# A change to a kernel

A Trainium2 kernel in raw Bass. Each change is traced through the code before it is run; then its result is given, and at the end why.

## The inputs

From the reference program:

~~~python
kernel_name = 'mk_conv_preact_d4_conv_nchw512_r2_907f02'
~~~

The reference program's inputs, by name, type and shape:

~~~text
x: float32 [16, 256, 32, 32]
L0_conv_w: float32 [256, 256]
L0_conv_bias: float32 [256]
L1_conv_w_v: float32 [32, 32, 8]
L1_conv_w1: float32 [16, 32, 8]
L1_conv_gn_gamma: float32 [128]
L1_conv_gn_beta: float32 [128]
L1_conv_w2: float32 [18, 16]
L1_conv_b2: float32 [18]
L2_conv_dw_w: float32 [256, 1, 3, 3]
L2_conv_dw_b: float32 [256]
L2_conv_bn1_g: float32 [256]
L2_conv_bn1_b: float32 [256]
L2_conv_bn1_m: float32 [256]
L2_conv_bn1_v: float32 [256]
L2_conv_pw_w: float32 [256, 256, 1, 1]
L2_conv_pw_b: float32 [256]
L2_conv_bn2_g: float32 [256]
L2_conv_bn2_b: float32 [256]
L2_conv_bn2_m: float32 [256]
L2_conv_bn2_v: float32 [256]
L3_conv_dw_w: float32 [256, 1, 3, 3]
L3_conv_dw_b: float32 [256]
L3_conv_ln_g: float32 [256]
L3_conv_ln_b: float32 [256]
L3_conv_off_w: float32 [256, 288]
L3_conv_off_b: float32 [288]
L3_conv_mask_w: float32 [256, 144]
L3_conv_mask_b: float32 [144]
L3_conv_in_w: float32 [256, 256]
L3_conv_in_b: float32 [256]
L3_conv_out_w: float32 [256, 256]
L3_conv_out_b: float32 [256]
~~~

## The kernel

This version passes the check below. Parts that the changes do not touch are left out, as marked.

~~~python
from contextlib import ExitStack
from itertools import accumulate, count
import concourse.bass as bass
import numpy as np
from concourse import mybir
F32 = mybir.dt.float32
I32 = mybir.dt.int32
ALU = mybir.AluOpType
ACT = mybir.ActivationFunctionType
AX = mybir.AxisListType
P = 128
B, C, H, W = 16, 256, 32, 32
K = C // P
N = H * W
HALF = N // 2
HR = H // 2
TILES = N // P
# ... lines 18 to 20 left out
TAPS = 9
G = 16
CG = C // G
OM = G * 3 * TAPS
TG = TILES * G
REACH = 3
E = 2 * REACH + 1
R = REACH + 1
D = 2 * R + 1
# ... lines 30 to 35 left out
HG = JB * G
QROWS = H // 4
Q = QROWS * W
XB, XP = 2, 16
YI, YB = 4, 8
QB = QROWS // YI
REACHED = YI + 2 * R
RUN = G * YI
RUNS = REACHED * RUN
SPAN = REACHED * BW
# ... lines 46 to 51 stand in the diff
SAVED = 3
POINTS = TAPS * TG
TOP = 16
UNSET = 1000
FAR = 4096
LEAD = 3
END = 1 << 30
STEP = {"gn0": -LEAD, "L0": 3}
for _name, _after, _steps in (("L1", "L0", 16), ("dyn", "L1", 9), ("L2", "dyn", 11), ("pw", "L2", 9), ("L3", "pw", 4),
                              ("ln", "L3", 11), ("om", "ln", 5), ("sparse", "om", 8), ("end", "sparse", 4)):
# ... lines 62 to 70 stand in the diff
FIRST_BAND_AT = STEP["om"] + 6
SAMPLE_AT = [STEP["L1"] + 1.1, STEP["L2"] + 2, STEP["L3"] + 2, STEP["om"] + 5]
SECOND_AT = [STEP["L1"] + 6.5, STEP["L2"] + 3, STEP["L3"] + 3, STEP["om"] + 6]
EVICT_AT = [(STEP["L1"] + 3.5, STEP["L1"] + 8.3), (STEP["L2"] + 3.1, STEP["L2"] + 4.5), (STEP["L3"] + 3.1, STEP["L3"] + 5.2),
            (STEP["om"] + 5.6, STEP["om"] + 8)]
PROJECT_AT = [STEP["dyn"] + 1.5, STEP["L2"] + 5.5, STEP["L3"] + 5.6, STEP["om"] + 8.5]
RESULT_AT = [STEP["dyn"] + 3.1, STEP["pw"], STEP["ln"] - 1, STEP["end"]]
POINTERS_AT, PLACES_AT, VALUES_AT, TURNED_AT, MIXED_AT = (STEP["L0"] + i for i in (1.5, 4.5, 8.5, 9.5, 11.5))
def merged(*streams):
    at = [next(stream, END) for stream in streams]
# ... lines 81 to 83 left out
        at[i] = next(streams[i], END)
def weave(*streams):
    at = [next(stream, END) for stream in streams]
    while min(at) < END:
        i = at.index(min(at))
        at[i] = next(streams[i], END)
COLS = {}
_at = 0
# ... lines 92 to 98 stand in the diff
WTS = {}
_at = 0
for _name, _n in (("w0", C), ("wv", C), ("w1", P), ("pw", C), ("in_w", C), ("om_w", OM), ("out_w", C)):
    WTS[_name] = (_at, _n)
# ... lines 103 to 105 left out
_at = 0
for _name, _n in (("ident", P), ("group8", P), ("mean256", P), ("code", TG), ("tap_code", TAPS), ("earlier", P), ("pixel_code", Q), ("place", TOP), ("ones", TOP), ("group_code", G), ("floor_scale", 5), ("table_at", 3),
                  ("row_at", 2), ("step_scale", 2), ("step_shift", 2), ("partition", TOP), ("minus_e", E),
                  ("half", 2), ("eps", 1)):
# ... lines 110 to 116 stand in the diff
            return ctx.enter_context(nc.sbuf_tensor(name, shape, dt))
        def sem(name):
            return ctx.enter_context(nc.semaphore(name))
        def dram(name, shape):
            return nc.dram_tensor(name, shape, F32, kind="Internal").ap()
        img_dram = dram("img_dram", [B, PADH, PADW, C])
        taps_dram = dram("taps_dram", [2, YB, REACHED, ROW])
        om_dram = dram("om_dram", [B, 3, P, POINTS])
        om_now = [dram(f"om_now_{i}", [3, P, POINTS]) for i in range(2)]
        keys_dram = dram("keys_dram", [B, P, POINTS])
# ... lines 127 to 140 stand in the diff
        om = sb("om", [P, 3, TAPS, TG])
        hatx = sb("hatx", [P, E, TAPS, HG])
        haty = sb("haty", [P, E, TAPS, HG])
        spread = sb("spread", [P, 2, 3, E, HG])
        partial = sb("partial", [P, 3 * E * HG + RING * RUNS])
        band = sb("band", [P, QB, JB, SLOTS, G, YI])
        near = sb("near", [P, JB, C])
# ... lines 148 to 154 left out
        small = sb("small", [P, 64])
# ... lines 156 to 160 left out
        zeros = sb("zeros", [P, P])
# ... lines 162 to 169 left out
        acc = work[:, 0:K * N].rearrange("p (k n) -> p k n", k=K)
# ... lines 171 to 188 left out
        def col(name, i=0, n=1):
            return cols[:, COLS[name][0] + i:COLS[name][0] + i + n]
        def wt(name, k, a=0, n=None):
# ... lines 192 to 197 stand in the diff
        s_zero = sem("s_border_zeroed")
        s_zeroed_dram = sem("s_dram_zeroed")
        s_vset = sem("s_vector_setup")
# ... lines 201 to 207 left out
        s_norm = sem("s_normed")
        s_q = sem("s_q_psum")
# ... lines 210 to 219 left out
        s_t1 = sem("s_t_psum")
        s_tsc = sem("s_t_scale")
        s_tr = sem("s_t_relu")
# ... lines 223 to 239 stand in the diff
        s_dw3 = sem("s_depthwise3_done")
        s_mean = sem("s_ln_mean_psum")
        s_cent = sem("s_ln_centered")
# ... lines 243 to 261 left out
        s_omd = sem("s_offsets_and_mask_in_dram")
# ... lines 263 to 292 left out
        s_s = sem("s_sampled_psum")
        s_samp = sem("s_sampled_sbuf")
        s_chunk = sem("s_x_and_sparse_quarter_loaded")
# ... lines 296 to 302 stand in the diff
        def bank(b, n=512, at=0):
# ... lines 304 to 309 stand in the diff
            if value > 0:
                eng.wait_ge(semaphore, value)
        def slot_of(n):
            return n % SAVED, n // SAVED + 1
        ticks = count()
        def wait_apart(eng, semaphore, value):
            eng.wait_ge(semaphore, value)
            if eng is nc.gpsimd:
# ... lines 318 to 330 left out
        def _(sp):
            def load_x(f):
                if f > 0:
                    slot, uses = slot_of(f - 1)
                    sp.wait_ge(s_xmidw[slot], uses * 16)
                sp.dma_start(x[:, :, :], x_in[bass.ds(f, 1)].rearrange("o (k p) n -> p (o k) n", p=P))\
                    .then_inc(s_x, 16)
            load_x(0)
            sp.dma_start(cst[:, :], consts_in).then_inc(s_load, 16)
            sp.dma_start(cols[:, :], cols_in).then_inc(s_load, 16)
            sp.dma_start(rows[:, :], rows_in).then_inc(s_load, 16)
# ... lines 342 to 347 stand in the diff
            flat = img_dram.rearrange("s y x c -> (s y x c)").rearrange("(p n) -> p n", p=P)
            total = B * PIXELS * C // P
            fills = 0
            for a in range(0, total, width):
                n = min(width, total - a)
                sp.dma_start(flat[:, a:a + n], blank[:, 0:n]).then_inc(s_zeroed_dram, 16)
                fills += 1
            flat = taps_dram.rearrange("s b r n -> (s b r n)").rearrange("(p n) -> p n", p=P)
            total = 2 * YB * REACHED * ROW // P
            for a in range(0, total, width):
                n = min(width, total - a)
                sp.dma_start(flat[:, a:a + n], blank[:, 0:n]).then_inc(s_zeroed_dram, 16)
                fills += 1
            def load_band(n, quarter):
                wait(sp, s_s, 2 * (4 * n + quarter))
# ... lines 363 to 371 left out
            def side(f):
                yield STEP["L3"] + 1
                slot, uses = slot_of(f)
                sp.wait_ge(s_xmid, f + 1)
                sp.dma_start(xmid_dram[slot], xflat).then_inc(s_xmidw[slot], 16)
                yield STEP["L3"] + 8
                if f == 0:
                    sp.wait_ge(s_zeroed_dram, 16 * fills)
                for t in range(TILES):
                    if t % 2 == 0:
                        yield STEP["L3"] + 8 + t // 2
                    sp.wait_ge(s_xprs, f * TILES + t + 1)
# ... lines 384 to 388 left out
                sp.wait_ge(s_keys, f + 1)
                sp.dma_start(keys_dram[f], keys[:, :]).then_inc(s_omd, 16)
                for c in range(3):
                    table = mout[:, :] if c == 2 else om[:, c, :, :].rearrange("p m a -> p (m a)")
                    sp.dma_start(om_now[f % 2][c], table).then_inc(s_omd, 16)
                    sp.dma_start(om_dram[f, c], table).then_inc(s_omd, 16)
            def taps(n):
                yield STEP["gn0"]
                wait(sp, s_bl, PHASE_LOADS * 4 * (n - 1))
                for u in range(UNITS):
                    yield SUM_AT[u] + 0.4
                    half, dx = u // D, u % D - R
                    r = (n * UNITS + u) % RING
                    sp.wait_ge(s_wrow, n * UNITS + u + 1)
                    first, last = max(0, -dx - half * XP), min(XP, W - dx - half * XP)
                    seen = half * XP + first + dx
                    for b in range(YB):
                        to = taps_dram[n % 2, b]
                        cells = bass.AP(to.tensor, to.offset + seen // BW * BLOCK + seen % BW * CELL + (seen % BW - dx + R) * RUN,
                                        [[CELL + RUN, last - first], [ROW, REACHED], [1, RUN]])
                        sp.dma_start(cells, ring[b * XP + first:b * XP + last, r, :].rearrange("p (r c) -> p r c", r=REACHED))\
                            .then_inc(s_w2[r], 16)
                yield FIRST_BAND_AT
                for r in range(RING):
                    sp.wait_ge(s_w2[r], 16 * YB * ROWS_A_SLOT * (n + 1))
                slot, uses = slot_of(n)
                sp.wait_ge(s_imgw[slot], uses * 16 * TILES)
                load_band(n, 0)
            def sample(n):
                slot, uses = slot_of(n)
                for quarter in range(4):
# ... lines 420 to 422 left out
                    wait(sp, s_stored, 16 * k)
                    sp.wait_ge(s_xmidw[slot], uses * 16)
# ... lines 425 to 430 left out
                    sp.wait_ge(s_res, k + 1)
# ... lines 432 to 434 left out
            sp.wait_ge(s_stored, batches * 4 * 16)
            sp.wait_ge(s_more, 1)
        @block.tensor
        def _(pe):
            pe.wait_ge(s_load, 16 * N_LOAD)
            pe.wait_ge(s_zero, 6)
            def group_stats(stat, c):
                pe.wait_ge(s_gstat, stat)
                pe.matmul(bank(7, c), cst_("group8"), small[:, 0:c], start=True, stop=True).then_inc(s_gsum, 1)
            def product(b, w, t, signal):
                for k in range(K):
                    mm = pe.matmul(bank(b), w(k), t(k), start=(k == 0), stop=(k == K - 1))
                mm.then_inc(signal, 1)
            def half_of(t3, h):
                return lambda k: t3[:, k, h * HALF:(h + 1) * HALF]
            def side(f):
# ... lines 451 to 459 stand in the diff
                    for t in (2 * j, 2 * j + 1):
                        for k in range(K):
                            mm = pe.transpose(bank(4 + j, P, (t % 2) * C + k * P), q[:, k, t * P:(t + 1) * P], ident)
                    mm.then_inc(s_qt, 1)
                yield STEP["L0"] + 6
                pe.wait_ge(s_qta, f * 4 + 4)
                for k in range(K):
                    for t in range(TILES):
                        mm = pe.matmul(bank(4, C, k * C), qT[:, t, k * P:(k + 1) * P], qT[:, t, :],
# ... lines 469 to 471 left out
                mm.then_inc(s_sc, 1)
                yield STEP["L0"] + 11
                pe.wait_ge(s_e, f * 2 + 2)
                for d in range(K):
                    for k in range(K):
                        mm = pe.transpose(bank(5, P, d * C + k * P), e[:, k, d * P:(d + 1) * P], ident)
                mm.then_inc(s_et, 1)
                yield STEP["L0"] + 13
                pe.wait_ge(s_ets, f + 1)
                for j in range(4):
                    product(4 + j, lambda d: et[:, d, j // 2 * P:(j // 2 + 1) * P], half_of(q, j % 2), s_att)
                    yield STEP["L0"] + 14 + j // 2
# ... lines 484 to 502 stand in the diff
                    half, tap, h = i // (2 * TAPS), i // 2 % TAPS, i % 2
                    if i >= 4:
                        pe.wait_ge(s_wu, f * 2 * K * TAPS + i - 3)
                    pe.matmul(bank(4 + i % 4), w2x[:, half, tap, :], tr[:, h * HALF:(h + 1) * HALF],
                              start=True, stop=True).then_inc(s_w, 1)
                    if i % 4 == 3:
# ... lines 509 to 534 stand in the diff
                pe.wait_ge(s_sq, f * 2 + 2)
                for h in range(2):
                    product(4 + h, lambda k: cst_("mean256"), half_of(acc, h), s_lvar)
                yield STEP["om"]
                pe.wait_ge(s_gelu, f * 2 + 2)
                for t in range(TILES):
                    if t >= 4:
                        pe.wait_ge(s_oms, f * TILES + t - 3)
                    for k in range(K):
                        mm = pe.matmul(bank(4 + t % 4, OM), acc[:, k, t * P:(t + 1) * P], wt("om_w", k),
                                       start=(k == 0), stop=(k == K - 1))
                    mm.then_inc(s_om, 1)
                    yield STEP["om"] + (t + 1) // 2
                yield STEP["sparse"] + 1
                wait(pe, s_res, 4 * (f - 2) + 3)
# ... lines 550 to 555 stand in the diff
            def point_list(way, turn):
                pe.wait_ge(s_ranked[way], turn + 1)
                for j in range(TOP):
                    mm = pe.matmul(bank(2, 2, 8), ranked[:, j, :], tops[:, :, j], start=(j == 0), stop=(j == TOP - 1))
                mm.then_inc(s_list[way], 1)
            def turn_values(way, turn):
                pe.wait_ge(s_val[way], turn + 1)
                for k in range(K):
                    mm = pe.transpose(bank(3, FOUND, k * FOUND), value[:, k * P:(k + 1) * P], ident)
                mm.then_inc(s_vt[way], 1)
            def mix_values(way, turn):
                pe.wait_ge(s_vts[way], turn + 1)
                for k in range(K):
                    mm = pe.matmul(bank(2, C, 256), valueT[:, k, :], wt("out_w", k), start=(k == 0), stop=(k == K - 1))
                mm.then_inc(s_u[way], 1)
# ... lines 571 to 577 left out
            def rows_of_weights(n):
                for u in range(UNITS):
# ... lines 580 to 582 left out
                    wait(pe, s_wrow, at)
                    parts = spread[:, at % 2, :, :, :].rearrange("p j e a -> p j (e a)")
                    inner = (D - 2) * HG
                    pe.matmul(bank(1, inner), ident, parts[:, 1, :], start=True, stop=False)
                    pe.matmul(bank(1, inner - HG), ident, parts[:, 0, HG:E * HG], start=False, stop=False)
                    pe.matmul(bank(1, inner - HG, HG), ident, parts[:, 2, 0:inner - HG], start=False, stop=True).then_inc(s_sum, 1)
            def taps(n):
                yield from merged(far_points(n), rows_of_weights(n))
            def sample(n):
                for quarter in range(4):
                    at = 4 * n + quarter
                    for part in range(2):
                        yield (SAMPLE_AT, SECOND_AT)[part][quarter]
                        wait(pe, s_samp, 2 * at + part)
# ... lines 597 to 601 left out
                        for c in range(2):
                            for j in range(JB):
                                a, z = R if j == 0 else 0, SLOTS - R if j == JB - 1 else SLOTS
                                for s in range(4):
# ... lines 606 to 608 left out
                                    mm = pe.matmul(o, near[:, j, g * CG:(g + 1) * CG], band[:, :, j, a:z, g, :],
                                                   start=(c == 0 and j == 0), stop=(j == JB - 1), skip_group_check=True)
                        mm.then_inc(s_s, 1)
# ... lines 612 to 614 left out
                    wait(pe, s_res, at - 1)
                    for half in range(2):
# ... lines 617 to 619 left out
                        mm = pe.matmul(o, mixed[:, n % 2, half * P:(half + 1) * P], onehot[:, :], start=False, stop=True)
                    mm.then_inc(s_o, 1)
            run(side, taps, sample)
            pe.wait_ge(s_total, batches)
            pe.wait_ge(s_res, 4 * batches)
            pe.matmul(bank(2, batches), cst_("mean256")[0:1, :], more_row[0:1, :], start=True, stop=True).then_inc(s_totals, 1)
            pe.wait_ge(s_runs, 2)
            first = pe.value_load(runs_i[0:1, 0:1], min_val=0, max_val=1 << 20)
            end = pe.value_load(runs_i[0:1, 1:2], min_val=0, max_val=1 << 20)
            with pe.Fori(first, end) as it:
# ... lines 630 to 635 left out
                for k in range(K):
                    for h in range(2):
                        if k:
                            pe.wait_ge(s_new, it * 2 * K + h + 1)
                        pe.matmul(bank(2 + h), value[:, k * P:(k + 1) * P], more_at[:, h * HALF:(h + 1) * HALF],
                                  start=True, stop=True).then_inc(s_part, 1)
        @block.vector
# ... lines 643 to 649 stand in the diff
            vec.memset(red[:, :], 0.0).then_inc(s_zero, 1)
            vec.memset(ring, 0.0).then_inc(s_zero, 1)
            ve.wait_ge(s_zero, 7)
            ve.wait_ge(s_load, 16 * N_LOAD)
            for i, bn in enumerate(("bn1", "bn2")):
                vec.tensor_scalar(col(bn + "_v", 0, K), col(bn + "_v", 0, K), BN_EPS, None, ALU.add)\
# ... lines 656 to 672 left out
            ve.wait_ge(s_zero, 6)
            chain, weights_chain = [0], [0]
            def link(ins):
                chain[0] += 1
                ins.then_inc(s_v, 1)
                ve.wait_ge(s_v, chain[0])
            def build(ins):
                weights_chain[0] += 1
                ins.then_inc(s_wb, 1)
                return weights_chain[0]
            def side(f):
                def moments(src, c, stat, start):
                    for k in range(c):
                        for h in range(2):
                            last = vec.bn_stats(stats[:, k, h, :], src(k, h))
                    link(last)
                    for k in range(c):
                        last = vec.bn_aggr(small[:, 2 * k:2 * k + 2], stats[:, k, :, :].rearrange("p a b -> p (a b)"))
# ... lines 691 to 693 left out
                    vec.tensor_tensor(var, var, small[:, 8:8 + c], ALU.add).then_inc(s_gstat, 1)
                    yield start + 2
                    ve.wait_ge(s_gsum, stat)
                    link(vec.tensor_copy(small[:, 12:12 + 2 * c], bank(7, 2 * c)))
                    mean, msq = small[:, 12:12 + 2 * c:2], small[:, 13:12 + 2 * c:2]
                    vec.tensor_scalar(small[:, 52:52 + c], mean, -1.0, None, ALU.mult)
                    link(vec.tensor_tensor(small[:, 20:20 + c], mean, mean, ALU.mult))
                    link(vec.tensor_tensor(small[:, 24:24 + c], msq, small[:, 20:20 + c], ALU.subtract))
                    vec.tensor_scalar(small[:, 24:24 + c], small[:, 24:24 + c], GN_EPS, None, ALU.add)\
# ... lines 703 to 722 stand in the diff
                yield STEP["L0"] + 10
                ve.wait_ge(s_sc, f + 1)
                vec.tensor_reduce(small[:, 32:34], bank(4).rearrange("p (m d) -> p m d", m=K), AX.X, ALU.max,
# ... lines 726 to 728 left out
                link(vec.reciprocal(small[:, 36:38], small[:, 34:36]))
                for j in range(4):
# ... lines 731 to 733 left out
                    last = vec.scalar_tensor_tensor(out=o, in0=bank(4 + j), scalar=small[:, 36 + j // 2:37 + j // 2],
                                                    in1=o, op0=ALU.mult, op1=ALU.add)
                last.then_inc(s_x1, 1)
# ... lines 737 to 740 left out
                ve.wait_ge(s_t1, f * 2 + 2)
# ... lines 742 to 746 left out
                vec.tensor_tensor(small[:, 41:42], col("t_beta"), small[:, 42:43], ALU.subtract).then_inc(s_tsc, 1)
# ... lines 748 to 751 left out
                for i in range(K * TAPS * 2):
                    half, tap, h = i // (2 * TAPS), i // 2 % TAPS, i % 2
                    if i % 4 == 0:
                        yield STEP["dyn"] + i // 4 + 1
                    wait(ve, s_v, summed)
# ... lines 757 to 763 left out
                    if h == 1 and tap > 0:
                        ve.wait_ge(s_wu, f * 2 * K * TAPS + i + 1)
                        o = acc[:, half, :]
                        chain[0] += 1
                        summed = chain[0]
                        vec.tensor_tensor(o, o, work[:, 3 * N:4 * N], ALU.add).then_inc(s_v, 1)
                yield STEP["dyn"] + 10
                ve.wait_ge(s_v, summed)
# ... lines 772 to 782 stand in the diff
                for k in range(K):
                    vec.tensor_scalar(pwm[:, k, :], wt("pw", k), small[:, 46 + k:47 + k], None, ALU.mult)\
                        .then_inc(s_pwm, 1)
                yield STEP["pw"] + 3
                ve.wait_ge(s_h2, f * 4 + 4)
                for k in range(K):
                    last = vec.tensor_reduce(small[:, 48 + k:49 + k], acc[:, k, :], AX.X, ALU.max)
                link(last)
                link(vec.tensor_scalar(small[:, 50:52], small[:, 48:50], PW_THRESH, None, ALU.is_ge))
                for k in range(K):
                    last = vec.scalar_tensor_tensor(out=x[:, k, :], in0=acc[:, k, :], scalar=small[:, 50 + k:51 + k],
                                                    in1=x[:, k, :], op0=ALU.mult, op1=ALU.add)
                last.then_inc(s_xmid, 1)
# ... lines 796 to 808 stand in the diff
                ve.wait_ge(s_mean, f * 2 + 2)
                for k in range(K):
                    for h in range(2):
                        o = q[:, k, h * HALF:(h + 1) * HALF]
                        last = vec.tensor_tensor(o, o, bank(4 + h), ALU.subtract)
                    last.then_inc(s_cent, 1)
                yield STEP["ln"] + 4
# ... lines 816 to 819 left out
                wait(ve, s_hx, 2 * f)
                wait(ve, s_hy, 2 * f)
                for t in range(TILES):
                    yield STEP["om"] + (t + 1) // 2
                    ve.wait_ge(s_om, f * TILES + t + 1)
                    at = t * G
                    vec.tensor_tensor(om[:, :, :, at:at + G].rearrange("p c m g -> p (c m) g"),
                                      bank(4 + t % 4, OM).rearrange("p (c g) -> p c g", g=G),
                                      rows[:, C:C + OM].rearrange("p (c g) -> p c g", g=G), ALU.add).then_inc(s_oms, 1)
                yield STEP["om"] + 5
                ve.wait_ge(s_oms, f * TILES + TILES)
# ... lines 831 to 844 left out
                wait(ve, s_omd, f * 112)
# ... lines 846 to 850 left out
                vec.tensor_tensor(mask, mask, mout[:, :], ALU.subtract).then_inc(s_keys, 1)
# ... lines 852 to 857 left out
            tap, cell, across, block, side_of = (floored[:, i:i + 1] for i in range(5))
# ... lines 859 to 862 left out
            turn, image, old_limit, offset = (rs[:, i:i + 1] for i in range(124, 128))
# ... lines 864 to 913 left out
            def pixels_at(way, turn, then):
# ... lines 915 to 924 left out
                inner, outer = cornerw[:, 2:4], cornerw[:, 0:2]
# ... lines 926 to 987 left out
            def rows_of_weights(n):
                for u in range(UNITS):
                    yield BUILD_AT[u]
                    half, dx = u // D, u % D - R
# ... lines 992 to 1013 left out
            def taps(n):
                yield from merged(far_points(n), rows_of_weights(n))
            def sample(n):
                for quarter in range(4):
# ... lines 1018 to 1025 left out
                    for half in range(2):
                        last = vec.scalar_tensor_tensor(out=res[:, half, :], in0=bank(2 + quarter % 2, Q, half * Q),
# ... lines 1028 to 1038 left out
            first = ve.value_load(runs_i[0:1, 0:1], min_val=0, max_val=1 << 20)
            end = ve.value_load(runs_i[0:1, 1:2], min_val=0, max_val=1 << 20)
            link(vec.tensor_copy(small[:, 60:61], cst_("eps")))
            with ve.Fori(first, end) as it:
# ... lines 1043 to 1072 left out
                for quarter in range(4):
                    last = vec.tensor_scalar(more_at[:, quarter * Q:(quarter + 1) * Q], cst_("pixel_code"), float(quarter * Q), lin,
                                             ALU.add, ALU.is_equal)
                last.then_inc(s_onehot, 1)
                keep_turned(1, it)
                ve.wait_ge(s_u[1], it + 1)
                vec.tensor_copy(value, bank(2, C, 256)).then_inc(s_us[1], 1)
# ... lines 1080 to 1090 left out
        def _(ac):
            act = nc.scalar
            ac.wait_ge(s_load, 16 * N_LOAD)
            ac.wait_ge(s_vset, 12)
            absolutes = [0]
            def hats(n, half):
                wait(ac, s_wb, n * BUILT[-1] + (BUILT[D - 1] if half else 0))
                for c, hat, signal in ((0, hatx, s_hx), (1, haty, s_hy)):
                    for i in range(E):
                        absolutes[0] += 1
                        act.activation(hat[:, i, :, :], om[:, c, :, half * HG:(half + 1) * HG], ACT.Abs,
                                       bias=cst_("minus_e")[:, i:i + 1]).then_inc(s_a, 1)
                    ac.wait_ge(s_a, absolutes[0])
                    flat = hat[:, :, :, :].rearrange("p e m a -> p (e m a)")
                    act.activation(flat, flat, ACT.Relu, bias=1.0, scale=-1.0).then_inc(signal, 1)
            def side(f):
# ... lines 1107 to 1121 stand in the diff
                    ac.wait_ge(s_q, f * 4 + j + 1)
                    act.activation(q[:, j // 2, j % 2 * HALF:(j % 2 + 1) * HALF], bank(4 + j), ACT.Identity,
                                   bias=col("q_bias", j // 2)).then_inc(s_qs, 1)
                yield STEP["L0"] + 5
                for j in range(4):
                    ac.wait_ge(s_qt, f * 4 + j + 1)
                    act.activation(qT[:, 2 * j:2 * j + 2, :].rearrange("p t c -> p (t c)"), bank(4 + j), ACT.Copy)\
                        .then_inc(s_qta, 1)
                yield STEP["L0"] + 10
                ac.wait_ge(s_mx, f + 1)
                for k in range(K):
                    act.activation(e[:, k, :], bank(4, C, k * C), ACT.Exp, bias=small[:, 32 + k:33 + k],
                                   accum_out=small[:, 34 + k:35 + k]).then_inc(s_e, 1)
                yield STEP["L0"] + 12
                ac.wait_ge(s_et, f + 1)
                act.activation(et[:, :, :].rearrange("p k n -> p (k n)"), bank(5), ACT.Copy).then_inc(s_ets, 1)
                yield from group_norm(1, STEP["L1"])
                yield STEP["L1"] + 6
                ac.wait_ge(s_xvz, f + 1)
                def keep_xv(j, b):
                    ac.wait_ge(s_xv, f * 4 + j + 1)
                    act.activation(rows_of(xvp, j // 2, j % 2), bank(b).rearrange("p (h w) -> p h w", w=W),
                                   ACT.Copy).then_inc(s_xvs, 1)
# ... lines 1145 to 1149 left out
                ac.wait_ge(s_tsc, f + 1)
                act.activation(tr, ps[:, 4:6, :].rearrange("p b n -> p (b n)"), ACT.Relu, bias=small[:, 41:42],
                               scale=small[:, 40:41]).then_inc(s_tr, 1)
# ... lines 1153 to 1176 stand in the diff
                yield STEP["ln"] + 3
                for h in range(2):
                    ac.wait_ge(s_lvar, f * 2 + h + 1)
                    act.activation(tr[:, h * HALF:(h + 1) * HALF], bank(4 + h), ACT.Sqrt, bias=cst_("eps"))\
                        .then_inc(s_sd, 1)
                yield STEP["ln"] + 4
                for k in range(K):
                    ac.wait_ge(s_xhat, f * 2 + k + 1)
                    for xb in range(XB):
                        last = act.activation(acc[:, k, xb * HALF:(xb + 1) * HALF].rearrange("p (i b x) -> p b i x", i=YI, b=YB),
                                              q[:, k, :].rearrange("p (b i c x) -> p b i c x", b=YB, i=YI, c=XB)[:, :, :, xb, :],
                                              ACT.Gelu, bias=col("ln_b", k), scale=col("ln_g", k))
                    last.then_inc(s_gelu, 1)
                yield STEP["om"] + 6
                wait(ac, s_omd, f * 112)
                ac.wait_ge(s_msub, f + 1)
                mask = om[:, 2, :, :].rearrange("p m a -> p (m a)")
                act.activation(mask, mask, ACT.Exp).then_inc(s_mexp, 1)
                for c, o in enumerate((mout, keys)):
                    act.activation(o[:, :], om[:, c, :, :].rearrange("p m a -> p (m a)"), ACT.Abs).then_inc(s_abs, 1)
                yield STEP["om"] + 7
                ac.wait_ge(s_keys, f + 1)
                act.activation(qx[:, POINTS:2 * POINTS], keys[:, :], ACT.Sign, accum_out=runs[:, 0:1]).then_inc(s_counted, 1)
# ... lines 1200 to 1204 left out
            def rows_of_weights(n):
                for u in range(UNITS):
# ... lines 1207 to 1209 left out
                    wait(ac, s_w2[r], 16 * YB * (at // RING))
                    ac.wait_ge(s_sum, at + 1)
# ... lines 1212 to 1216 left out
                    act.activation(bass.AP(o.tensor, o.offset + RUN, [list(o.ap[0]), [RUN, D - 2]] + skew),
                                   bank(1, (D - 2) * HG).rearrange("p (d i g) -> p d i g", d=D - 2, i=YI), ACT.Copy).then_inc(s_wrow, 1)
            def taps(n):
                yield from merged(second_hats(n), rows_of_weights(n))
# ... lines 1221 to 1231 left out
        def _(po):
# ... lines 1233 to 1282 left out
            def taps(n):
                slot, uses = slot_of(n)
                yield POINTERS_AT
                po.wait_ge(s_omd, (n + 1) * 112)
                po.wait_ge(s_ptr[0], n + 1)
                gather_table(om_now[n % 2].rearrange("c p (n o) -> (c p n) o", o=1), s_got[0])
                yield PLACES_AT
                po.wait_ge(s_imgw[slot], uses * 16 * TILES)
                po.wait_ge(s_idx[0], n + 1)
                gather_pixels(s_gd[0])
# ... lines 1293 to 1300 left out
            first = po.value_load(runs_i[0:1, 0:1], min_val=0, max_val=1 << 20)
# ... lines 1302 to 1356 left out
def lay_out(inp):
# ... lines 1358 to 1374 left out
    w2 = a["L1_conv_w2"].reshape(K, TAPS, P // 8)
    w2x = np.zeros((P // 8, 8, K, TAPS, P // 8, 8), np.float32)
    for g in range(8):
        for c in range(P // 8):
            w2x[:, g, :, :, c, g] = w2[:, perm[g], :].transpose(2, 0, 1)
    b2 = a["L1_conv_b2"].reshape(K, TAPS)[:, perm]
# ... lines 1381 to 1392 stand in the diff
            c[f"{bn}_{v}"] = two(a[f"L2_conv_{bn}_{v}"])
# ... lines 1394 to 1399 stand in the diff
def kernel(**inputs):
# ... lines 1401 to 1407 stand in the diff
    r = run(nc, [arrays], core_ids=[0])
    return r.results[0]["out"].reshape(B, C, H, W)
~~~

## The check

Each version is built for the chip and then run in the instruction-level simulator with its race detector on. The run must end, and the outputs must be finite and agree with the reference within bounds. A version can fail by a data race, a semaphore race, a deadlock, NaN or inf, wrong values, a read of memory that it has not written, or a refusal by the build. The simulator fills memory that was never written with NaN and refuses most reads of bytes that still belong to an earlier tile. The race detector takes semaphore waits and drains, with what follows from them, as order. Queue order serves between TensorE's matmuls and transposes, except in the row-tile case below; on another engine it does not order a compute instruction's write after an earlier compute instruction's read, whatever the distance. It also counts as data races, when nothing orders them, two engines on one PSUM bank and 32-partition quadrant, reads included; two matmuls from different row tiles of one tiling mode into one bank and quadrant; and two Pool instructions in which different Q7 cores both read or both write the same 16 partitions, the cores being counted from each operand's start partition. A wait on an engine's compute instruction covers its earlier compute instructions. Most reads of SBUF or PSUM bytes last written under another tensor's name are refused, padding included.

## Change 1, to the kernel above

~~~diff
--- before.py
+++ after.py
@@ -46,6 +46,12 @@
 CELL = SLOTS * RUN
 BLOCK = BW * (CELL + RUN)
 ROW = JB * BLOCK
+PITCH = W + 1
+SHIFT = H * PITCH
+NORMED = SHIFT + 2
+QUAD = P // 4
+ROW_TAPS = (1, 0, 2)
+HALVES = (1, 0)
 PAIR = C + CG
 FOUND = P
 RING = 2
@@ -62,9 +68,10 @@
     STEP[_name] = STEP[_after] + _steps
 UNITS = 2 * D
 BUILD_AT = [STEP["gn0"] + 2.3] + [STEP["L0"] + i for i in (1, 2, 4, 6, 8, 11)] + [STEP["L1"] + 4.5, STEP["dyn"] + 0.2] \
-    + [STEP["L2"] + 3.5, STEP["pw"] + 1, STEP["pw"] + 2, STEP["L3"] + 3.5, STEP["ln"], STEP["ln"] + 2, STEP["ln"] + 3,
-       STEP["om"] - 0.1, STEP["om"] + 4]
-SUM_AT = [at + 1.6 for at in BUILD_AT]
+    + [STEP["L2"] + 3.5, STEP["L2"] + 4, STEP["L2"] + 4.5, STEP["L2"] + 5, STEP["pw"] + 1, STEP["L3"] + 3.5, STEP["L3"] + 6,
+       STEP["L3"] + 7, STEP["ln"] + 2]
+SUM_AT = [at + 1.6 for at in BUILD_AT[:9]] + [STEP["L2"] + 4.6, STEP["L2"] + 4.8, STEP["L2"] + 5.5, STEP["L2"] + 6.5, STEP["pw"] + 2.6,
+    STEP["L3"] + 5.1, STEP["L3"] + 7, STEP["L3"] + 8.2, STEP["ln"] + 3.6]
 TAPS_NEAR = [[i for i in range(3) if abs(u % D - R - (i - 1)) <= REACH] for u in range(UNITS)]
 BUILT = list(accumulate(2 * len(near) - 1 + (u % D == 0) for u, near in enumerate(TAPS_NEAR)))
 SECOND_HATS_AT = STEP["dyn"] + 1
@@ -92,7 +99,7 @@
 for _name, _n in (("q_bias", K), ("dw2_b", K), ("bn1_g", K), ("bn1_b", K), ("bn1_m", K), ("bn1_v", K),
                   ("pw_b", K), ("bn2_g", K), ("bn2_b", K), ("bn2_m", K), ("bn2_v", K), ("dw3_b", K),
                   ("ln_g", K), ("ln_b", K), ("out_b", K), ("t_gamma", 1), ("t_beta", 1),
-                  ("dw2", K * TAPS), ("dw3", K * TAPS), ("b2", K * TAPS)):
+                  ("b2", K * TAPS)):
     COLS[_name] = (_at, _n)
     _at += _n
 NCOLS = _at
@@ -110,7 +117,7 @@
     CST[_name] = (_at, _n)
     _at += _n
 NCST = _at
-def build(nc, x_in, weights_in, wout_in, w2x_in, cols_in, rows_in, consts_in, out, batches=B):
+def build(nc, x_in, weights_in, wout_in, wdw_in, w2x_in, cols_in, rows_in, consts_in, out, batches=B):
     ctx = ExitStack()
     with ctx:
         def sb(name, shape, dt=F32):
@@ -127,14 +134,15 @@
         xmid_dram = dram("xmid_dram", [SAVED, P, K * N])
         wts = sb("wts", [P, K, NWTS])
         wout = sb("wout", [P, 4, C])
+        wdw = sb("wdw", [P, 2, K * 4, 3, QUAD])
         w2x = sb("w2x", [P, K, TAPS, P])
         cols = sb("cols", [P, NCOLS])
         rows = sb("rows", [P, C + OM])
         cst = sb("cst", [P, NCST])
         x = sb("x", [P, K, N])
-        xp = sb("xp", [P, K, H + 2, W + 2])
+        xp = sb("xp", [P, K, NORMED])
         qx = sb("qx", [P, K * (H + 2) * (W + 2)])
-        work = sb("work", [P, 4 * N])
+        work = sb("work", [P, 4 * SHIFT])
         big = sb("big", [P, TILES, C])
         keys = sb("keys", [P, TAPS * TG])
         mout = sb("mout", [P, TAPS * TG])
@@ -192,6 +200,7 @@
             s, m = WTS[name]
             return wts[:, k, s + a:s + a + (m if n is None else n)]
         ident = cst_("ident")
+        flat = big[:, TILES // 2:, :].rearrange("p t c -> p (t c)").rearrange("p (k n) -> p k n", k=K)
         ps = ctx.enter_context(nc.psum_tensor("ps", [P, 8, 512], F32))
         s_load = sem("s_weights_loaded")
         s_x = sem("s_x_loaded")
@@ -223,17 +232,17 @@
         s_xv = sem("s_xv_psum")
         s_xvs = sem("s_xv_sbuf")
         s_xvz = sem("s_xv_border_zeroed")
-        s_dw0 = sem("s_depthwise_first_tap")
+        s_rep = [sem(f"s_shifted_copies_{i}") for i in range(K)]
+        s_dwp = sem("s_depthwise_psum")
+        s_flat = sem("s_normed_unbordered")
         s_w = sem("s_kernel_psum")
         s_wu = sem("s_kernel_used")
-        s_dw = sem("s_depthwise_done")
         s_h = sem("s_h_relu")
         s_pwm = sem("s_pruned_pointwise_weights")
         s_pw = sem("s_pointwise_psum")
         s_h2 = sem("s_h2_relu")
         s_xmid = sem("s_x_before_layer_3")
         s_xmidw = [sem(f"s_x_before_layer_3_in_dram_{i}") for i in range(SAVED)]
-        s_flat = sem("s_normed_unbordered")
         s_xpr = sem("s_xproj_psum")
         s_xprs = sem("s_xproj_sbuf")
         s_imgw = [sem(f"s_img_in_dram_{i}") for i in range(SAVED)]
@@ -296,7 +305,8 @@
         s_o = sem("s_out_psum")
         s_res = sem("s_x_final")
         s_stored = sem("s_x_stored")
-        N_LOAD = 6
+        N_LOAD = 7
+        COPIES = 16 * 3 * 4
         PHASE_LOADS = 16 * (QB * JB + JB)
         ROWS_A_SLOT = UNITS // RING
         block = ctx.enter_context(nc.Block())
@@ -304,6 +314,12 @@
             return ps[:, b, at:at + n]
         def rows_of(t3, k, half):
             return t3[:, k, 1 + half * HR:1 + (half + 1) * HR, 1:1 + W]
+        def inner(k, r0=0, nr=H):
+            return xp[:, k, 1:1 + SHIFT].rearrange("p (h w) -> p h w", w=PITCH)[:, r0:r0 + nr, 0:W]
+        def copies(k, j):
+            if k == 0:
+                return work[:, j * SHIFT:(j + 1) * SHIFT]
+            return (qx[:, 0:SHIFT], qx[:, SHIFT:2 * SHIFT], keys[:, 0:SHIFT], mout[:, 0:SHIFT])[j]
         def shifted(t3, k, i, j, r0=0, nr=H):
             return t3[:, k, r0 + i:r0 + i + nr, j:j + W]
         def wait(eng, semaphore, value):
@@ -342,6 +358,7 @@
             sp.dma_start(wts[:, :, :], weights_in.rearrange("k p n -> p k n")).then_inc(s_load, 16)
             sp.dma_start(w2x[:, :, :, :].rearrange("p k t n -> p (k t n)"), w2x_in).then_inc(s_load, 16)
             sp.dma_start(wout[:, :, :].rearrange("p g n -> p (g n)"), wout_in).then_inc(s_load, 16)
+            sp.dma_start(wdw[:, :, :, :, :].rearrange("p s g i n -> p (s g i n)"), wdw_in).then_inc(s_load, 16)
             sp.wait_ge(s_zero, 1)
             blank = band[:, :, :, :, :, :].rearrange("p b j s g i -> p (b j s g i)")
             width = QB * JB * CELL
@@ -451,9 +468,9 @@
                 yield STEP["gn0"] + 2
                 group_stats(f * 5 + 1, 4)
                 yield STEP["L0"]
-                pe.wait_ge(s_norm, f * 4 + 1)
+                pe.wait_ge(s_norm, f * 8 + 2)
                 for j in range(4):
-                    product(4 + j, lambda k: wt("w0", k, j // 2 * P, P), lambda k: rows_of(xp, k, j % 2), s_q)
+                    product(4 + j, lambda k: wt("w0", k, j // 2 * P, P), lambda k: inner(k, j % 2 * HR, HR), s_q)
                     yield STEP["L0"] + 1 + j
                 pe.wait_ge(s_qs, f * 4 + 4)
                 for j in range(4):
@@ -484,19 +501,19 @@
                 yield STEP["L1"] + 1
                 group_stats(f * 5 + 2, 4)
                 yield STEP["L1"] + 4
-                pe.wait_ge(s_norm, f * 4 + 2)
+                pe.wait_ge(s_norm, f * 8 + 4)
                 for h in range(2):
-                    product(4 + h, lambda k: wt("w1", k), lambda k: rows_of(xp, k, h), s_t1)
+                    product(4 + h, lambda k: wt("w1", k), lambda k: inner(k, h * HR, HR), s_t1)
                 for h in range(2):
                     yield STEP["L1"] + 5
-                    product(6 + h, lambda k: wt("wv", k, 0, P), lambda k: rows_of(xp, k, h), s_xv)
+                    product(6 + h, lambda k: wt("wv", k, 0, P), lambda k: inner(k, h * HR, HR), s_xv)
                 yield STEP["L1"] + 6
                 pe.wait_ge(s_xvs, f * 4 + 2)
                 group_stats(f * 5 + 3, 2)
-                product(6, lambda k: wt("wv", k, P, P), lambda k: rows_of(xp, k, 0), s_xv)
+                product(6, lambda k: wt("wv", k, P, P), lambda k: inner(k, 0, HR), s_xv)
                 yield STEP["L1"] + 8
                 pe.wait_ge(s_tr, f + 1)
-                product(4, lambda k: wt("wv", k, P, P), lambda k: rows_of(xp, k, 1), s_xv)
+                product(4, lambda k: wt("wv", k, P, P), lambda k: inner(k, HR, HR), s_xv)
                 yield STEP["dyn"]
                 pe.wait_ge(s_xvs, f * 4 + 4)
                 for i in range(K * TAPS * 2):
@@ -509,26 +526,31 @@
                         yield STEP["dyn"] + i // 4 + 1
                 yield STEP["L2"] + 1
                 group_stats(f * 5 + 4, 4)
+                for turn, k in enumerate(HALVES):
+                    yield STEP["L2"] + 5 + turn
+                    depthwise(f, 0, k)
                 yield STEP["pw"]
-                pe.wait_ge(s_h, f * 2 + 2)
+                pe.wait_ge(s_h, f * 4 + 4)
                 pe.wait_ge(s_pwm, f * 2 + 2)
                 for j in range(4):
                     product(4 + j, lambda k: pwm[:, k, j // 2 * P:(j // 2 + 1) * P], half_of(q, j % 2), s_pw)
                     yield STEP["pw"] + j // 2 + 1
                 yield STEP["L3"] + 1
                 group_stats(f * 5 + 5, 4)
-                yield STEP["L3"] + 5
-                pe.wait_ge(s_flat, f * 2 + 2)
+                yield STEP["L3"] + 4
                 for t in range(TILES):
+                    pe.wait_ge(s_flat, f * 4 + t // 4 * 2 + 2)
                     for k in range(K):
-                        mm = pe.matmul(bank(4 + t // 2, C, t % 2 * C), acc[:, k, t * P:(t + 1) * P],
+                        mm = pe.matmul(bank(4 + t // 2, C, t % 2 * C), flat[:, k, t % 4 * P:(t % 4 + 1) * P],
                                        wt("in_w", k), start=(k == 0), stop=(k == K - 1))
                     if t % 2:
                         mm.then_inc(s_xpr, 1)
-                        yield STEP["L3"] + 6 + t // 2
+                for turn, k in enumerate(HALVES):
+                    yield STEP["L3"] + 6 + 2 * turn
+                    pe.wait_ge(s_xprs, f * TILES + 4 * turn + 4)
+                    depthwise(f, 1, k)
                 yield STEP["ln"]
-                pe.wait_ge(s_xprs, f * TILES + TILES)
-                pe.wait_ge(s_dw3, f * 2 + 2)
+                pe.wait_ge(s_dw3, f * 4 + 4)
                 for h in range(2):
                     product(4 + h, lambda k: cst_("mean256"), half_of(q, h), s_mean)
                 yield STEP["ln"] + 2
@@ -550,6 +572,19 @@
                 first_ranks(0, f)
                 pe.wait_ge(s_counted, f + 1)
                 pe.matmul(ps[0:1, 2, 16:16 + P], runs[:, 0:1], ident, start=True, stop=True).then_inc(s_row, 1)
+            def depthwise(f, stage, k):
+                pe.wait_ge(s_rep[k], (2 * f + stage + 1) * COPIES)
+                for h in range(2):
+                    b = 4 + 2 * HALVES.index(k) + h
+                    for i in ROW_TAPS:
+                        first, last = max(h * HR, 1 - i), min((h + 1) * HR, H + 1 - i)
+                        for j in range(4):
+                            rows_in = copies(k, j)[0:3 * QUAD].rearrange("p (h w) -> p h w", w=PITCH)
+                            o = ps[j * QUAD:(j + 1) * QUAD, b, (first - h * HR) * W:(last - h * HR) * W]
+                            mm = pe.matmul(o.rearrange("p (h w) -> p h w", w=W), wdw[0:3 * QUAD, stage, k * 4 + j, i, :],
+                                           rows_in[:, first + i - 1:last + i - 1, 0:W],
+                                           start=(i == ROW_TAPS[0]), stop=(i == ROW_TAPS[-1]), skip_group_check=True)
+                    mm.then_inc(s_dwp, 1)
             def first_ranks(way, turn):
                 pe.wait_ge(s_cnt[way], turn + 1)
                 pe.matmul(bank(2, 1), cst_("earlier"), rs[:, 16:17], start=True, stop=True).then_inc(s_base[way], 1)
@@ -643,7 +678,7 @@
         def _(ve):
             vec = nc.vector
             vec.memset(band[:, :, :, :, :, :], 0.0).then_inc(s_zero, 1)
-            vec.memset(xp[:, :, :, :], 0.0).then_inc(s_zero, 1)
+            vec.memset(xp[:, :, :], 0.0).then_inc(s_zero, 1)
             vec.memset(spread[:, :, :, :, :], 0.0).then_inc(s_zero, 1)
             vec.memset(rs[:, :], 0.0).then_inc(s_zero, 1)
             vec.memset(zeros[:, :], 0.0).then_inc(s_zero, 1)
@@ -703,20 +738,6 @@
                         .then_inc(s_var, 1)
                 def group_norm(stat, start):
                     yield from moments(lambda k, h: x[:, k, h * HALF:(h + 1) * HALF], K, stat, start)
-                def depthwise(dst, w, start, before):
-                    ve.wait_ge(s_dw0, before + 2)
-                    for tap in range(1, TAPS):
-                        for k in range(K):
-                            o = dst[:, k, :].rearrange("p (h w) -> p h w", h=H)
-                            last = vec.scalar_tensor_tensor(out=o, in0=shifted(xp, k, tap // 3, tap % 3),
-                                                            scalar=col(w, k * TAPS + tap), in1=o,
-                                                            op0=ALU.mult, op1=ALU.add)
-                            if tap == TAPS - 1:
-                                last.then_inc(s_dw if w == "dw2" else s_dw3, 1)
-                            else:
-                                link(last)
-                        if tap % 2 == 0:
-                            yield start + tap // 2
                 yield STEP["gn0"]
                 ve.wait_ge(s_x, f * 16 + 16)
                 yield from group_norm(f * 5 + 1, STEP["gn0"])
@@ -772,11 +793,9 @@
                 link(vec.tensor_tensor(xflat, xflat, work[:, 0:K * N], ALU.add))
                 yield STEP["L2"]
                 yield from group_norm(f * 5 + 4, STEP["L2"])
-                yield STEP["L2"] + 4
-                yield from depthwise(acc, "dw2", STEP["L2"] + 4, f * 4)
                 yield STEP["pw"] - 1
-                ve.wait_ge(s_h, f * 2 + 2)
-                for k in range(K):
+                for turn, k in enumerate(HALVES):
+                    ve.wait_ge(s_h, f * 4 + 2 * turn + 2)
                     last = vec.tensor_reduce(small[:, 44 + k:45 + k], q[:, k, :], AX.X, ALU.max)
                 link(last)
                 link(vec.tensor_scalar(small[:, 46:48], small[:, 44:46], DW_THRESH, None, ALU.is_ge))
@@ -796,13 +815,10 @@
                 ve.wait_ge(s_xmid, f + 1)
                 yield STEP["L3"]
                 yield from group_norm(f * 5 + 5, STEP["L3"])
-                yield STEP["L3"] + 4
-                yield from depthwise(q, "dw3", STEP["L3"] + 4, f * 4 + 2)
+                yield STEP["L3"] + 5
                 for t in range(TILES):
-                    if t % 4 == 0:
-                        yield STEP["L3"] + 8 + t // 4
                     if t % 2 == 0:
-                        ve.wait_ge(s_xpr, f * 4 + t // 2 + 1)
+                        ve.wait_ge(s_xpr, f * 4 + (t // 2 + 1 if t < 4 else 4))
                     vec.tensor_tensor(big[:, t, :], bank(4 + t // 2, C, t % 2 * C), rows[:, 0:C], ALU.add)\
                         .then_inc(s_xprs, 1)
                 yield STEP["ln"] + 1
@@ -1107,15 +1123,18 @@
                 def group_norm(i, start):
                     yield start + 3
                     ac.wait_ge(s_rstd, f * 9 + (2, 4, 7, 9)[i])
-                    for k in range(K):
-                        last = act.activation(xp[:, k, 1:1 + H, 1:1 + W], x[:, k, :].rearrange("p (h w) -> p h w", h=H),
-                                              ACT.Identity, bias=small[:, 54 + k:55 + k], scale=small[:, 28 + k:29 + k])
-                    last.then_inc(s_norm, 1)
-                def first_tap(dst, w, bias, i):
-                    ac.wait_ge(s_norm, f * 4 + i)
-                    for k in range(K):
-                        act.activation(dst[:, k, :].rearrange("p (h w) -> p h w", h=H), shifted(xp, k, 0, 0), ACT.Identity,
-                                       bias=0.0 if bias is None else col(bias, k), scale=col(w, k * TAPS)).then_inc(s_dw0, 1)
+                    for k in HALVES:
+                        act.activation(inner(k), x[:, k, :].rearrange("p (h w) -> p h w", h=H),
+                                       ACT.Identity, bias=small[:, 54 + k:55 + k], scale=small[:, 28 + k:29 + k])\
+                            .then_inc(s_norm, 1)
+                def replicate(i, turns):
+                    for turn in turns:
+                        k = HALVES[turn]
+                        ac.wait_ge(s_norm, f * 8 + 2 * i + turn + 1)
+                        for j in range(4):
+                            for dx in range(3):
+                                ac.dma_start(copies(k, j)[dx * QUAD:(dx + 1) * QUAD, :],
+                                             xp[j * QUAD:(j + 1) * QUAD, k, dx:dx + SHIFT]).then_inc(s_rep[k], 16)
                 yield from group_norm(0, STEP["gn0"] - 1)
                 for j in range(4):
                     yield STEP["L0"] + 1 + j
@@ -1153,24 +1172,33 @@
                 yield STEP["dyn"]
                 keep_xv(3, 4)
                 yield from group_norm(2, STEP["L2"])
-                first_tap(acc, "dw2", None, 3)
-                yield STEP["pw"] - 2
-                for k in range(K):
-                    ac.wait_ge(s_dw, f * 2 + k + 1)
-                    act.activation(q[:, k, :], acc[:, k, :], ACT.Relu, bias=col("dw2_b", k), scale=col("bn1_g", k))\
-                        .then_inc(s_h, 1)
+                wait(ac, s_omd, f * 112)
+                replicate(2, (0, 1))
+                for turn, k in enumerate(HALVES):
+                    yield STEP["L2"] + 5.1 + turn
+                    for h in range(2):
+                        ac.wait_ge(s_dwp, f * 8 + (h + 3 if turn else 2))
+                        act.activation(q[:, k, h * HALF:(h + 1) * HALF], bank(4 + 2 * turn + h), ACT.Relu,
+                                       bias=col("dw2_b", k), scale=col("bn1_g", k)).then_inc(s_h, 1)
                 for j in range(4):
                     yield STEP["pw"] + 1 + j // 2
                     ac.wait_ge(s_pw, f * 4 + j + 1)
                     act.activation(acc[:, j // 2, j % 2 * HALF:(j % 2 + 1) * HALF], bank(4 + j), ACT.Relu,
                                    bias=col("pw_b", j // 2), scale=col("bn2_g", j // 2)).then_inc(s_h2, 1)
                 yield from group_norm(3, STEP["L3"])
-                first_tap(q, "dw3", "dw3_b", 4)
-                for k in range(K):
-                    act.activation(acc[:, k, :].rearrange("p (h w) -> p h w", h=H), xp[:, k, 1:1 + H, 1:1 + W], ACT.Copy)\
-                        .then_inc(s_flat, 1)
+                for turn in range(2):
+                    replicate(3, (turn,))
+                    wait(ac, s_xpr, f * 4 + 2 * turn)
+                    for k in range(K):
+                        act.activation(flat[:, k, :].rearrange("p (h w) -> p h w", w=W), inner(k, turn * HR, HR), ACT.Copy)\
+                            .then_inc(s_flat, 1)
+                for turn, k in enumerate(HALVES):
+                    yield STEP["L3"] + 6.1 + 2 * turn
+                    for h in range(2):
+                        ac.wait_ge(s_dwp, f * 8 + 4 + (h + 3 if turn else 2))
+                        act.activation(q[:, k, h * HALF:(h + 1) * HALF], bank(4 + 2 * turn + h), ACT.Identity,
+                                       bias=col("dw3_b", k)).then_inc(s_dw3, 1)
                 yield STEP["ln"] + 1
-                ac.wait_ge(s_xpr, f * 4 + 4)
                 for k in range(K):
                     ac.wait_ge(s_cent, f * 2 + k + 1)
                     act.activation(acc[:, k, :], q[:, k, :], ACT.Square).then_inc(s_sq, 1)
@@ -1381,12 +1409,14 @@
     b2 = np.tile(b2.transpose(1, 0, 2).reshape(8, K * TAPS), (P // 8, 1))
     def two(v):
         return v.reshape(K, P).T
-    def taps(w):
-        return w.reshape(K, P, TAPS).transpose(1, 0, 2).reshape(P, K * TAPS)
+    wdw = np.zeros((4, QUAD, 2, K * 4, 3, QUAD), np.float32)
+    for stage, w in enumerate((a["L2_conv_dw_w"], a["L3_conv_dw_w"])):
+        for c in range(QUAD):
+            wdw[:3, c, stage, :, :, c] = w.reshape(K * 4, QUAD, 3, 3)[:, c].transpose(2, 0, 1)
     c = {"q_bias": two(a["L0_conv_bias"]), "dw2_b": two(a["L2_conv_dw_b"]), "pw_b": two(a["L2_conv_pw_b"]),
          "dw3_b": two(a["L3_conv_dw_b"]), "ln_g": two(a["L3_conv_ln_g"]), "ln_b": two(a["L3_conv_ln_b"]),
          "out_b": two(a["L3_conv_out_b"]), "t_gamma": a["L1_conv_gn_gamma"].reshape(P, 1),
-         "t_beta": a["L1_conv_gn_beta"].reshape(P, 1), "dw2": taps(a["L2_conv_dw_w"]), "dw3": taps(a["L3_conv_dw_w"]),
+         "t_beta": a["L1_conv_gn_beta"].reshape(P, 1),
          "b2": b2}
     for bn in ("bn1", "bn2"):
         for v in "gbmv":
@@ -1394,6 +1424,7 @@
     cols = np.concatenate([c[name] for name in COLS], 1)
     rows = np.tile(np.concatenate([a["L3_conv_in_b"], om_b])[None], (P, 1))
     arrays = {"x_in": a["x"].reshape(B, C, N), "weights_in": weights, "wout_in": wout.reshape(P, 4 * C),
+              "wdw_in": wdw.reshape(P, 2 * K * 4 * 3 * QUAD),
               "w2x_in": w2x.reshape(P, K * TAPS * P),
               "cols_in": cols, "rows_in": rows, "consts_in": consts()}
     return {k: np.ascontiguousarray(v) for k, v in arrays.items()}
@@ -1401,7 +1432,7 @@
     import concourse.bacc as bacc
     from concourse.bass_utils import run_bass_kernel_spmd as run
     arrays = lay_out(inputs)
-    nc = bacc.Bacc("TRN2", target_bir_lowering=False, num_devices=1)
+    nc = bacc.Bacc("TRN2", target_bir_lowering=False, num_devices=1, dynamic_dma_scratch_size=8192)
     args = {k: nc.dram_tensor(k, v.shape, F32, kind="ExternalInput").ap() for k, v in arrays.items()}
     out = nc.dram_tensor("out", (B, C, N), F32, kind="ExternalOutput").ap()
     build(nc, out=out, **args)
~~~

### Trace

1. The diff, hunk by hunk.
- Constants: PITCH=33, SHIFT=1056, NORMED=1058, QUAD=32, ROW_TAPS, HALVES=(1,0); BUILD_AT and SUM_AT respaced.
- COLS loses dw2 and dw3; `build` gains `wdw_in`; SBUF gains `wdw`; `xp` shrinks to [P,2,1058]; `work` grows to 4*1056.
- `flat` is a view of `big[:, 4:, :]`; semaphores `s_rep[2]`, `s_dwp` new; `s_dw0`, `s_dw` removed; N_LOAD 7; COPIES=192.
- SP: one more load. PE: inputs through `inner`, `depthwise` on banks 4 to 7, projection from `flat`.
- DVE: depthwise removed, waits recounted. ACT: `replicate` DMAs, evictions, flat copies.
- Host: `wdw` array; DMA scratch 8192.

2. Space. wdw: 2*8*3*32=1536 floats, 6144 bytes. xp: from 2*34*34=2312 to 2116 floats, −784. work: from 4096 to 4224, +512. cols: −36 floats, −144. Sum about +5728 bytes per partition. The scratch drops from 16384 to 8192, releasing 8192 if it is per-partition bytes. The total cannot be formed, since many tensors are left out; the trade suggests it fits.

3. Aliases in `copies`. For k=0, `work[:, j*1056:(j+1)*1056]`, j≤3 ends at 4224: inside. For k=1, `qx[:,0:1056]`, `qx[:,1056:2112]` within 2312; `keys` and `mout` hold TAPS*TG=9*128=1152 ≥ 1056. In bounds. Only partitions 0..95 are written (dx*32), and the matmul reads `[0:3*QUAD]`, 96 partitions. K=96 operands from partition 0 are legal; wdw[0:96] likewise.

4. Padding geometry. `inner` puts row h at 1+33h, columns 0..31; the cell 1+33h+32 is the shared zero, and cell 0 and 1057 are zero. Copy dx takes `xp[.., dx:dx+1056]`, so position 33h+w holds xp[dx+33h+w] = pixel (h, w+dx−1). For w=0, dx=0: xp[33h], which is the pad of row h−1 or cell 0: zero. For w=31, dx=2: xp[33h+33], pad of row h: zero. The memset of all xp supplies zeros; `inner` never writes pads. Right values. Does another xp reader remain? `xvp` comes from left-out lines; `rows_of(xvp,...)` uses pitch 34 and by its name lies in qx (2312 = 2*34*34). The `s_xvz` border zeroing of qx is per image ("s_xvz, f+1"), so overwriting qx in layer 2 is repaired each image.

5. Tap matmuls. For i=1: rows h*16..h*16+16, full 512 columns, start=True. i=0: first=max(h*16,1); reads rows first−1; output offset (first−h*16)*32. For h=0: rows 1..15, output 32..512, 480 columns. i=2: h=1: last=min(32,31)=31. Correct; `start` is on the full cover. The four j write quadrants j*32, so first_mm clears separate quadrant × bank regions, as the Trainium skill's PSUM page says. M=32 at column tile j*32; row tile starts at 0 for 96 rows. All have the same row tile, different column tiles, disjoint quadrants: not a row-tile conflict. Moving AP: partition, [33,rows],[1,32]; output 2-D 3-dim; legal. Is a 96-row with 32-column tile legal? A row size of 96 rounds to 128, starting at 0; column 32. The group8-like uses do not settle this, but no start-position rule is broken.

6. Weights layout. wdw axes (4,QUAD,2,8,3,QUAD): partition = dx*32+c; value `w.reshape(8,32,3,3)[:,c]` has shape [8,ky,kx], transposed (2,0,1) to [kx,8,ky], assigned to wdw[:3,c,stage,:,:,c] . The index mixes a slice, integers c, stage, slices and integer c: integers separated by slices move the broadcast dimension first, but scalar integers are basic indexing, so the result shape is (3,8,3). Matches. Group k*4+j holds channel k*128+j*32+c: right.

7. s_norm counts. Eight per image: two per group norm. PE layer 0 waits f*8+2, layer 1 f*8+4. Replicate(2): f*8+4+turn+1 = 5,6; replicate(3): 7,8. Right. ACT issues k=1 first, so turn 0 corresponds to HALVES[0]=1. Right. Each wait can be met only by in-order ACT increments.

8. s_rep counts. Each k: 12 DMAs*16=192 per stage; COPIES=192; wait (2f+stage+1)*192. A next stage's DMAs must not start before the previous total is reached: they wait on s_norm, which depends on the earlier depthwise. Full-count waits only. SBUF to SBUF DMA on 32 partitions from the ACT queue: legal.

9. Overwrite of xp while copies read it. group_norm(3) writes xp after `s_rstd`, which follows the layer-2 result through s_dwp, s_h, s_pw: PE waited on s_rep for both. group_norm(0) of image f+1 writes xp at gn0: ACT program order after its layer-3 waits on s_dwp, which follow s_rep. Ordered. group_norm(0) is scheduled at gn0−1+3, after the previous image's L3 in ACT's own stream.

10. Banks, layer 2. depthwise(k=1) into banks 4,5; k=0 into 6,7. Bank prior users: the dynamic weights' `bank(4+i%4)` read by ACT or DVE with s_wu; PE waits inside are `s_wu ... i-3`, so the last four are unconfirmed there. But s_rep follows s_norm, which follows s_rstd on group 4 after DVE's last sum of acc into x, so those reads are finished. Pointwise banks 4..7 follow s_h f*4+4. ACT eviction: turn 0 waits f*8+2 (both halves); turn 1, h+3 = 3,4. While ACT reads bank 4, PE writes 6,7: separate. Semaphore s_dwp layer 3: +4: 6, 7, 8. Consistent.

11. Banks, layer 3. The projection writes banks 4..7, t//2, before depthwise. Prior users: pointwise banks read by ACT, s_h2; DVE waits h2 and issues xmid, then group norm 5; s_flat ⇒ s_norm ⇒ past. Good. `s_flat` waits f*4+2 for t<4, +4 for t≥4. ACT: turn 1 rewrites `flat` after waiting s_xpr f*4+2, meaning t=0..3 read by PE. For turn 0, wait f*4 of the previous image. Good. Then DVE writes `big[:, t]`: for t<4 it writes big[:,0:4], not flat; for t≥4 writes big[:,4..7] = flat, waits s_xpr f*4+4: all matmuls done. DVE's write after ACT's write of flat follows through PE. Depthwise(k=1) banks 4,5 wait s_xprs f*8+4 (t=0..3 evicted), k=0 waits f*8+8. Right.

12. Is `flat` free when ACT writes big[:,4:] for image f? The earlier contents are xproj of image f−1, DMA'd out to img_dram (s_imgw). What orders ACT's write after those DMA reads? Previously DVE wrote big after lines left out in that hunk? The old DVE loop shows no s_imgw wait, only s_xpr. ACT now does `wait(ac, s_omd, f*112)` in layer 2. SP issues s_omd after the img DMAs, but issue is not completion; the s_omd total of 112 = 7*16 covers seven DMAs: keys and six tables. Does anything on ACT follow s_imgw? Pool `po.wait_ge(s_imgw[slot], uses*16*TILES)` at PLACES_AT in taps, then gathers; taps for n=f−1 run during image f from STEP L0+4.5. SP waits s_imgw at FIRST_BAND_AT, late. `big` also holds other uses: qT in layer 0 and e/et may be views of big; the old writers of qT then already needed such an order in left-out lines. qT [P,TILES,C] matches big's shape exactly; if it is big, ACT itself overwrote it in layer 0 in passing code and some wait covers it. The line is left out; Pool's far-point path (s_u, mixed) also precedes DVE's work in image f at L0+11.5, which DVE then carries into s_rstd. So an order chain by L3 exists either way: s_imgw → gather → s_gd → DVE → s_rstd → ACT.

13. Does flat's other tenant conflict: q data such as `e`, `pwm`, `near` overlapping? `pwm` is used in layer 2 pointwise, prior to flat and finished before L3. Closed on timing.

14. Layer 2 copies into keys and mout. Readers from image f−1: keys_dram, om_now, om_dram DMAs (s_omd f*112, waited). Other readers: ACT's Sign into qx with `s_counted`, own engine; DVE `mask − mout` etc. Sign reads keys and writes qx[:, POINTS:2*POINTS] with POINTS=1152, i.e. to 2304. Its readers: the ranking, far points? The DVE line 852-857 and the first-rank search may read keys or qx during the sparse steps, before L2 of f+1. The qx border zeroing already reuses qx at L1, so it must be ordered there. Readers of keys in taps: the gather uses om_now, in DRAM. mout as hats? `hats` reads om. Plausibly clean.

15. Layer 2 copies into `work` for k=0: replicate turn 1 writes work[:,0:4224] after s_norm 6. Prior users: acc = work[:,0:2048], tr, o. DVE's `link(tensor_tensor(xflat, xflat, work...))` precedes s_rstd; PE read tr, ended before. The pointwise eviction then writes acc over copies of k=0: ACT waits s_pw, PE after depthwise. Layer 3 copies again overwrite acc: DVE reads acc into xmid, before s_rstd. Squares write acc after s_cent ⇒ s_dw3 ⇒ depthwise done. Good. For layer 3 the keys/mout copies k=1 are rewritten after layer-2 matmuls (via s_dwp). DVE's and ACT's later writes of mout and keys at om follow.

16. q in layer 2: ACT writes q halves; prior readers of q (attention matmuls) finished. If `q` were inside work or qx, copies would clash: in the old code q coexisted with acc and xp, and work beyond acc contains `work[:, 3N:4N]` and tr. q is read by pointwise and ACT writes q while k=0 copies in work are still being read by PE (turn 0's eviction at L2+5.1 against depthwise k=0). q's definition is left out; if q = qx-based, then k=1 copies are done by f*8+2, which is exactly why the wait is `2` for turn 0, and q[:,1] is written then. This deliberate wait implies q overlaps qx: q[:,1] and q[:,0] only overlap the finished k=1 copies. Consistent: HALVES order and the wait for both halves protect it. In layer 3 the k=1 copies into qx overwrite q: readers of q, pointwise and DVE max, finished before s_rstd.

17. Does big replace acc in time for `spread`, `partial`? `partial` holds ring; untouched. BUILD_AT/SUM_AT are 18 each: 9+9, and 9+9. Build u=10 at L2+4, sum u=9 at L2+4.6: spread has two slots. Build 11 at L2+4.5 needs slot 1 free from sum of u=9 at L2+4.6. DVE's build 11 waits on s_wrow of 9, so PE must reach sum 9; PE's side stream before that has group_stats at L2+1, and depthwise comes later, at L2+5. No reverse dependency: sum 9 depends on s_wrow of 8 and build 9. Build 12 at L2+5 waits sum 10 at L2+4.8, before the depthwise in PE. ACT's eviction of sum 9 at its own key about L2+4.6 or later sits between replicate and evictions. Build 13 at pw+1 needs sum 11 (L2+5.5); PE there follows depthwise k=1, which needs ACT replicate, issued at L2+3. Fine. Sum 12 at L2+6.5 after depthwise k=0 at L2+6; STEP pw = L2+9. Sum 16 L3+8.2, needs build 16 L3+7; DVE first does the evictions at L3+5, which wait s_xpr 4, from PE at L3+4: no cycle. PE depthwise at L3+6 waits s_xprs; DVE's build 14 at L3+3.5 and 15 at L3+6 wait for sums 12 and 13, earlier in PE. ACT's `wait(ac, s_xpr, ...)` at L3+3 on PE L3+4, as far as the sums go: PE first does sums up to 13 at pw+2.6, requiring ACT wrow earlier; PE's sampling at L3+3, which waits for s_samp, is not traced here. Closed for the sums.

18. Weighing. Values, counts and banks hold where printed; the remaining risk lies in hidden aliases and hidden readers of keys/mout/qx. The riskiest new access is the copies into keys and mout, closed by `wait(ac, s_omd, f * 112)`. A pass is the forecast.

Verdict before the run: it passes the check (chance of passing: 68 in 100).

### Result

The version failed with a data race.

~~~text
RaceCondition: Single-core race (core 0)
READ(xp) without proper synchronization with prior op WRITE(xp) which is Activation instruction #56, but this READ is only synchronized with Activation instructions through #55.
Prior Instruction I-27283 : ACT Activation out=[dt.float32@xp_set+1:[[2116, 128], [33, 32], [1, 32]]] in=[dt.float32@x_set:[[2048, 128], [1, 1024]], dt.float32@small_set+54:[[64, 128], [1, 1]], dt.float32@small_set+28:[[64, 128], [1, 1]], 0] func=ActivationFunctionType.Identity  update:S[s_normed]++1
Current Instruction I-27297 : ACT Activation out=[dt.float32@big_set+1024:[[2048, 128], [1, 512]]] in=[dt.float32@xp_set+1:[[2116, 128], [33, 16], [1, 32]], 0, 1, 0] func=ActivationFunctionType.Copy  update:S[s_normed_unbordered]++1
~~~

## Why change 1 failed

Another version passed the same check. Against the failing version:

~~~diff
--- before.py
+++ after.py
@@ -1187,7 +1187,9 @@
                                    bias=col("pw_b", j // 2), scale=col("bn2_g", j // 2)).then_inc(s_h2, 1)
                 yield from group_norm(3, STEP["L3"])
                 for turn in range(2):
+                    yield STEP["L3"] + 3 + turn
                     replicate(3, (turn,))
+                    ac.wait_ge(s_norm, f * 8 + 8)
                     wait(ac, s_xpr, f * 4 + 2 * turn)
                     for k in range(K):
                         act.activation(flat[:, k, :].rearrange("p (h w) -> p h w", w=W), inner(k, turn * HR, HR), ACT.Copy)\
~~~

The message reports a read of `xp` by an `ACT.Copy` whose writer, an `ACT.Identity` signalling `s_normed`, is Activation #56, while the read is ordered only through #55.

In `group_norm(3, ...)` the loop `for k in HALVES` writes k=1 first and k=0 second, so `s_norm` reaches f*8+7 after k=1 and f*8+8 after k=0. `replicate(3, (0,))` waits for `f * 8 + 2 * i + turn + 1` = f*8+7, which covers k=1 alone. The flat copy that follows runs `for k in range(K)`, so it starts with `inner(0, 0, HR)`, the half still uncovered. The offsets agree: input `xp_set+1` with 16 rows is k=0, turn 0, and output `big_set+1024` is the start of `flat`. Turn 1 waits for f*8+8 through its own `replicate`.

`ac.wait_ge(s_norm, f * 8 + 8)` supplies the missing order and is a real cure. The added `yield` adds no wait; it moves turn 1 to a later place in ACT's own issue order.

The deciding rule comes from the check: waits and drains count as order, and queue order serves only TensorE. Harm on a chip is unclear (not run): the Trainium skill's VectorE page reports a stale ScalarE accumulator output read without a semaphore, but here 12 DMA issues stand between write and read.

The trace in hindsight. Step 7 is where it fell short. It computed "replicate(3): 7,8", called it right, which holds for the DMAs that `replicate` issues, and closed on who increments `s_norm`. It never asked which reads each value covers. Step 11 then followed `s_flat`, `flat` and `s_xpr`, treating the copy's destination and its PSUM users; the source, `inner(k, turn * HR, HR)`, was not visited as a read of bytes that the same engine had just written. No step names a wait that orders this read after the k=0 write.

The printed code showed the gap. Turn 0 waits for 7, `HALVES = (1, 0)` makes 7 mean k=1, and the copy begins at k=0. The removed block showed it too: `first_tap` held `ac.wait_ge(s_norm, f * 4 + i)`, where `s_norm` rose once after both halves, and that wait protected the old flat copies behind it. Step 1 named the removed semaphores but not this wait.

Step 14 also ended on "Plausibly clean" without a closing line. Step 18 then placed the remaining risk in hidden aliases and hidden readers, although the fault lay between two printed ACT instructions.

To carry over. When one semaphore increment per layer is split into one per half, recheck every later reader on the same ACT queue: find which half each wait value covers and compare it with the order in which the reader visits the halves.
